# A change to a kernel

A Trainium2 kernel in Tile. Each change is traced through the code before it is run; then its result is given, and at the end why.

## The inputs

From the reference program:

~~~python
kernel_name = 'mk_adaln_ffn_d1_seqx_r4_c4f3bc'
~~~

The reference program's inputs, by name, type and shape:

~~~text
x: float32 [8, 256, 512]
cond_2048: float32 [8, 512]
L0_cond_W_ih: float32 [512, 1536]
L0_cond_W_hh: float32 [512, 1536]
L0_cond_b_ih: float32 [1536]
L0_cond_b_hh: float32 [1536]
L0_ffn_w_gate: float32 [512, 8]
L0_ffn_w_gate_up: float32 [8, 512, 512]
L0_ffn_w_down: float32 [8, 256, 512]
L0_ffn_w_sh_gate_up: float32 [512, 2048]
L0_ffn_w_sh_down: float32 [1024, 512]
~~~

## The kernel

This version passes the check below.

~~~python
from contextlib import ExitStack
import concourse.bass as bass
import concourse.tile as tile
from concourse import mybir
from concourse.masks import make_identity
from concourse._compat import with_exitstack
F32 = mybir.dt.float32
AF = mybir.ActivationFunctionType
ALU = mybir.AluOpType
AX = mybir.AxisListType
PSUM = bass.MemoryType.PSUM
P = 128
TS = 16
SC = 4
NS = 2
@with_exitstack
def kernel_body(
    ctx: ExitStack,
    tc: tile.TileContext,
    x: bass.AP,
    h0: bass.AP,
    w_ih: bass.AP,
    w_hh: bass.AP,
    b_ih: bass.AP,
    b_hh: bass.AP,
    w_gate: bass.AP,
    w_gate_up: bass.AP,
    w_down: bass.AP,
    w_sh_gate_up: bass.AP,
    w_sh_down: bass.AP,
    out: bass.AP,
):
    nc = tc.nc
    B, T, D = x.shape
    G3 = w_ih.shape[1]
    E = w_gate.shape[1]
    IM = w_down.shape[1]
    ISH = w_sh_down.shape[0]
    NQ = D // P
    NB = T // TS
    NSH = ISH // IM
    NU = E + NSH
    NF = IM // P
    assert B * TS == P and D == 512 and G3 == 3 * D and IM == 256 and ISH % IM == 0
    const = ctx.enter_context(tc.tile_pool(name="const", bufs=1))
    wts = ctx.enter_context(tc.tile_pool(name="wts", bufs=1))
    stream = ctx.enter_context(tc.tile_pool(name="stream", bufs=2))
    xpool = ctx.enter_context(tc.tile_pool(name="xpool", bufs=4))
    state = ctx.enter_context(tc.tile_pool(name="state", bufs=1))
    two = ctx.enter_context(tc.tile_pool(name="two", bufs=2))
    three = ctx.enter_context(tc.tile_pool(name="three", bufs=3))
    dram = ctx.enter_context(tc.tile_pool(name="dram", bufs=1, space=bass.MemoryType.DRAM))
    ps_gru = ctx.enter_context(tc.tile_pool(name="ps_gru", bufs=1, space=PSUM))
    ps_mm = ctx.enter_context(tc.tile_pool(name="ps_mm", bufs=3, space=PSUM))
    ps_t = ctx.enter_context(tc.tile_pool(name="ps_t", bufs=2, space=PSUM))
    ps_o = ctx.enter_context(tc.tile_pool(name="ps_o", bufs=1, space=PSUM))
    x_tiles = {}
    def load_x(k):
        xt = xpool.tile([P, D], F32, tag="x", name=f"x_{k}")
        for b in range(B):
            nc.sync.dma_start(xt[b * TS : (b + 1) * TS, :], x[b, k * TS : (k + 1) * TS, :])
        x_tiles[k] = xt
    def load_w_ih(g, k):
        t = stream.tile([P, NQ, D], F32, tag="stream", name=f"wih_{k}_{g}")
        nc.sync.dma_start(t, w_ih[:, g * D : (g + 1) * D].rearrange("(q p) n -> p q n", p=P))
        return t
    def load_w_sh(c, k):
        t = stream.tile([P, NQ, 2, IM], F32, tag="stream", name=f"wsh_{k}_{c}")
        src = w_sh_gate_up.rearrange("(q p) (two c f) -> p q two c f", p=P, two=2, f=IM)
        for two_i in range(2):
            nc.sync.dma_start(t[:, :, two_i, :], src[:, :, two_i, c, :])
        return t.rearrange("p q two f -> p q (two f)")
    load_x(0)
    bias = const.tile([P, G3], F32, name="bias")
    nc.gpsimd.dma_start(bias, b_ih.partition_broadcast(P))
    gi = const.tile([P, 4, 4, P], F32, name="gi")
    gi_dram = [dram.tile([P, 4, 4 * P], F32, name=f"gid_{i}") for i in range(2)]
    seeds = [const.tile([P, SC, 4 * P], F32, name=f"seeds_{i}") for i in range(NS)]
    for sd in seeds:
        nc.gpsimd.memset(sd, 0.0)
    bias_h = stream.tile([P, G3], F32, tag="stream", name="bias_h")
    nc.gpsimd.dma_start(bias_h, b_hh.partition_broadcast(P))
    h = state.tile([P, NQ, 32], F32, name="h")
    nc.vector.memset(h, 0.0)
    h0v = h0.rearrange("b (q j i) -> b j q i", q=NQ, j=4)
    for j in range(4):
        nc.gpsimd.dma_start(h[32 * j : 32 * j + B], h0v[:, j])
    whh = wts.tile([P, NQ, G3], F32, name="whh")
    for q in range(NQ):
        nc.scalar.dma_start(whh[:, q, :], w_hh[q * P : (q + 1) * P, :])
    wg = wts.tile([P, NQ, E], F32, name="wg")
    nc.scalar.dma_start(wg, w_gate.rearrange("(q p) e -> p q e", p=P))
    w_up, w_dn = [], []
    wshd = w_sh_down.rearrange("(c f p) n -> c p f n", p=P, f=NF)
    for u in range(NU):
        t = wts.tile([P, NF, D], F32, name=f"wdn_{u}")
        if u < E:
            wu = wts.tile([P, NQ, 2 * IM], F32, name=f"wup_{u}")
            nc.scalar.dma_start(wu, w_gate_up[u].rearrange("(q p) n -> p q n", p=P))
            w_up.append(wu)
            nc.scalar.dma_start(t, w_down[u].rearrange("(f p) n -> p f n", p=P))
        else:
            nc.scalar.dma_start(t, wshd[u - E])
        w_dn.append(t)
    ident = const.tile([P, P], F32, name="ident")
    make_identity(nc, ident)
    before = const.tile([P, E, E], F32, name="before")
    nc.vector.memset(before, 0.0)
    for e in range(1, E):
        nc.vector.memset(before[:, e, 0:e], 1.0)
    nc.vector.tensor_tensor(bias[:, 0 : 2 * D], bias[:, 0 : 2 * D], bias_h[:, 0 : 2 * D], ALU.add)
    nc.vector.tensor_copy(
        gi[:, :, 2, :].rearrange("p j (q i) -> p j q i", i=32),
        bias_h[:, 2 * D : G3].rearrange("p (q j i) -> p j q i", j=4, i=32),
    )
    banks = [ps_gru.tile([P, 4 * P], F32, name=f"gates_{i}") for i in range(2)]
    for ps in banks:
        nc.tensor.matmul(ps[:, 0 : 3 * P], seeds[0][:, 0, 0:P], bias[:, 0 : 3 * P], start=True, stop=True)
    xT_of = {}
    def transpose_x(k):
        ps = ps_t.tile([P, NQ, P], F32, tag="tp", name=f"xTp_{k}")
        for q in range(NQ):
            nc.tensor.transpose(ps[:, q, :], x_tiles[k][:, q * P : (q + 1) * P], ident)
        xT = two.tile([P, NQ, P], F32, tag="xT", name=f"xT_{k}", bufs=1)
        nc.scalar.copy(xT, ps)
        xT_of[k] = xT
    def project(k, g):
        w = load_w_ih(g, k)
        ps = ps_mm.tile([P, D], F32, tag="mm", name=f"gip_{k}_{g}")
        for q in range(NQ):
            nc.tensor.matmul(ps, xT_of[k][:, q, :], w[:, q, :], start=(q == 0), stop=(q == NQ - 1))
        nc.vector.tensor_tensor(
            gi[:, :, (0, 1, 3)[g], :].rearrange("p j (q i) -> p j q i", i=32),
            ps.rearrange("p (q j i) -> p j q i", j=4, i=32),
            bias[:, g * D : (g + 1) * D].rearrange("p (q j i) -> p j q i", j=4, i=32),
            ALU.add,
        )
        if g == 2:
            nc.sync.dma_start(
                gi_dram[k % 2].rearrange("p j n -> p (j n)"),
                gi.rearrange("p j a n -> p (j a n)"),
            )
    def load_seeds(c):
        k, o = divmod(c * SC, TS)
        src = gi_dram[k % 2].rearrange("(b t) j n -> b j t n", t=TS)
        for j in range(4):
            nc.sync.dma_start(seeds[c % NS][32 * j : 32 * j + B], src[:, j, o : o + SC, :])
    def open_gates(n):
        c, t = divmod(n, SC)
        nc.scalar.copy(banks[n % 2][:, 0 : 3 * P], seeds[c % NS][:, t, 0 : 3 * P])
    hT_of = {}
    def transpose_state(n):
        hT = two.tile([P, NQ, 32], F32, tag="hT", name=f"hT_{n}")
        nc.vector.transpose(
            hT.rearrange("p q b -> p (q b)"), h.rearrange("p q i -> p (q i)")
        )
        hT_of[n] = hT
    whh_v = whh.rearrange("p q (a j i) -> p q a j i", j=4, i=32)
    hc_of = {}
    def step(n):
        k, t = divmod(n, TS)
        ps = banks[n % 2]
        c, ts = divmod(n, SC)
        hT = hT_of.pop(n)
        for q in range(NQ):
            for j in range(4):
                nc.tensor.matmul(
                    ps[32 * j : 32 * (j + 1), 0 : 3 * P].rearrange("p (a i) -> p a i", i=32),
                    hT[:, q, :],
                    whh_v[:, q, :, j, :],
                    start=False,
                    stop=(q == NQ - 1),
                    skip_group_check=True,
                )
        hf = h.rearrange("p q i -> p (q i)")
        rz = state.tile([P, 2 * P], F32, tag="rz", name=f"rz_{n}")
        nc.scalar.activation(rz, ps[:, 0 : 2 * P], AF.Sigmoid)
        nt = state.tile([P, P], F32, tag="nt", name=f"nt_{n}")
        nc.vector.tensor_tensor(nt, ps[:, 2 * P : 3 * P], rz[:, 0:P], ALU.mult)
        nc.vector.tensor_tensor(nt, seeds[c % NS][:, ts, 3 * P : 4 * P], nt, ALU.add)
        nn = state.tile([P, P], F32, tag="nn", name=f"nn_{n}")
        nc.scalar.activation(nn, nt, AF.Tanh)
        if n + 1 < T:
            open_gates(n + 1)
        omz = state.tile([P, P], F32, tag="omz", name=f"omz_{n}")
        nc.vector.tensor_scalar(omz, rz[:, P : 2 * P], -1.0, 1.0, ALU.mult, ALU.add)
        zh = state.tile([P, P], F32, tag="zh", name=f"zh_{n}")
        nc.vector.tensor_tensor(zh, rz[:, P : 2 * P], hf, ALU.mult)
        nc.vector.tensor_tensor(nn, omz, nn, ALU.mult)
        nc.vector.tensor_tensor(hf, nn, zh, ALU.add)
        transpose_state(n + 1)
        if t == 0:
            hc_of[k] = two.tile([P, NQ, P], F32, tag="hc", name=f"hc_{k}")
        nc.gpsimd.tensor_copy(
            hc_of[k].rearrange("p q (b t) -> p q b t", t=TS)[:, :, :, t],
            hT_of[n + 1][:, :, 0:B],
        )
    comb_of = {}
    def route(k):
        hc = hc_of[k]
        ps = ps_mm.tile([P, E], F32, tag="mm", name=f"lgp_{k}")
        for q in range(NQ):
            nc.tensor.matmul(ps, hc[:, q, :], wg[:, q, :], start=(q == 0), stop=(q == NQ - 1))
        lg = two.tile([P, E], F32, tag="lg", name=f"lg_{k}")
        nc.scalar.copy(lg, ps)
        of_j = lg.unsqueeze(1).broadcast_to([P, E, E])
        of_e = lg.unsqueeze(2).broadcast_to([P, E, E])
        gt = two.tile([P, E, E], F32, tag="gt", name=f"gt_{k}", bufs=1)
        eq = two.tile([P, E, E], F32, tag="eq", name=f"eq_{k}", bufs=1)
        nc.vector.tensor_tensor(gt, of_j, of_e, ALU.is_gt)
        nc.vector.tensor_tensor(eq, of_j, of_e, ALU.is_equal)
        nc.vector.tensor_tensor(eq, eq, before, ALU.mult)
        nc.vector.tensor_tensor(gt, gt, eq, ALU.add)
        rank = two.tile([P, E], F32, tag="rank", name=f"rank_{k}")
        nc.vector.tensor_reduce(rank, gt, AX.X, ALU.add)
        first = two.tile([P, E], F32, tag="first", name=f"first_{k}")
        second = two.tile([P, E], F32, tag="second", name=f"second_{k}")
        nc.vector.tensor_scalar(first, rank, 0.0, None, ALU.is_equal)
        nc.vector.tensor_scalar(second, rank, 1.0, None, ALU.is_equal)
        gap8 = two.tile([P, E], F32, tag="gap8", name=f"gap8_{k}")
        nc.vector.tensor_tensor(gap8, first, second, ALU.subtract)
        nc.vector.tensor_tensor(gap8, gap8, lg, ALU.mult)
        gap = two.tile([P, 1], F32, tag="gap", name=f"gap_{k}")
        nc.vector.tensor_reduce(gap, gap8, AX.X, ALU.add)
        w2 = two.tile([P, 2], F32, tag="w2", name=f"w2_{k}")
        nc.scalar.activation(w2[:, 0:1], gap, AF.Sigmoid)
        nc.scalar.activation(w2[:, 1:2], gap, AF.Sigmoid, scale=-1.0)
        comb = two.tile([P, E], F32, tag="comb", name=f"comb_{k}")
        nc.vector.tensor_scalar(comb, first, w2[:, 0:1], None, ALU.mult)
        nc.vector.scalar_tensor_tensor(comb, second, w2[:, 1:2], comb, ALU.mult, ALU.add)
        comb_of[k] = comb
    po_of = {}
    def unit_stages(k, order, u):
        box = {}
        def up():
            w = w_up[u] if u < E else load_w_sh(u - E, k)
            hc = hc_of[k]
            ps = ps_mm.tile([P, 2 * IM], F32, tag="mm", name=f"gu_{k}_{u}")
            for q in range(NQ):
                nc.tensor.matmul(ps, hc[:, q, :], w[:, q, :], start=(q == 0), stop=(q == NQ - 1))
            act = three.tile([P, IM], F32, tag="act", name=f"act_{k}_{u}")
            nc.scalar.activation(act, ps[:, 0:IM], AF.Sigmoid)
            if u < E:
                nc.vector.scalar_tensor_tensor(
                    act, ps[:, 0:IM], comb_of[k][:, u : u + 1], act, ALU.mult, ALU.mult
                )
            else:
                nc.vector.tensor_tensor(act, ps[:, 0:IM], act, ALU.mult)
            nc.vector.tensor_tensor(act, ps[:, IM : 2 * IM], act, ALU.mult)
            box["act"] = act
        def turn():
            ps = ps_t.tile([P, NF, P], F32, tag="tp", name=f"actTp_{k}_{u}")
            for f in range(NF):
                nc.tensor.transpose(ps[:, f, :], box["act"][:, f * P : (f + 1) * P], ident)
            actT = two.tile([P, NF, P], F32, tag="actT", name=f"actT_{k}_{u}")
            nc.scalar.copy(actT, ps)
            box["actT"] = actT
        def down():
            if order == 0:
                po_of[k] = ps_o.tile([P, D], F32, tag="po", name=f"po_{k}")
            for f in range(NF):
                nc.tensor.matmul(
                    po_of[k],
                    box["actT"][:, f, :],
                    w_dn[u][:, f, :],
                    start=(order == 0 and f == 0),
                    stop=(order == NU - 1 and f == NF - 1),
                )
            if order == NU - 1:
                xt = x_tiles.pop(k)
                nc.vector.tensor_tensor(xt, po_of.pop(k), xt, ALU.add)
                for b in range(B):
                    nc.gpsimd.dma_start(
                        out[b, k * TS : (k + 1) * TS, :], xt[b * TS : (b + 1) * TS, :]
                    )
        return up, turn, down
    waiting = []
    def advance(stages=None):
        if stages is not None:
            waiting.append(list(stages))
        for w in waiting:
            w.pop(0)()
        waiting[:] = [w for w in waiting if w]
    ffn_order = [E, 0, 1, E + 1, 2, 3, E + 2, 4, 5, E + 3, 6, 7]
    def window_units(k):
        ffn = []
        if k > 0:
            ffn = [unit_stages(k - 1, o, u) for o, u in enumerate(ffn_order)]
        if k + 1 < NB:
            for g, at in zip(range(3), (2, 5, 8)):
                ffn.insert(min(at, len(ffn)), (lambda g=g: project(k + 1, g),))
        return ffn
    transpose_x(0)
    for g in range(3):
        project(0, g)
    load_x(1)
    transpose_state(0)
    for c in range(NS):
        load_seeds(c)
    open_gates(0)
    for k in range(NB + 1):
        units = window_units(k)
        if k < NB:
            for t in range(TS):
                n = k * TS + t
                step(n)
                if (n + 1) % SC == 0 and (n + 1) // SC + NS - 1 < T // SC:
                    load_seeds((n + 1) // SC + NS - 1)
                if t == 0:
                    if k + 1 < NB:
                        transpose_x(k + 1)
                    if k > 0:
                        route(k - 1)
                if t == TS // 2 and k + 2 < NB:
                    load_x(k + 2)
                advance(units.pop(0) if units else None)
        else:
            route(k - 1)
            while units or waiting:
                advance(units.pop(0) if units else None)
_INS = [
    "x", "cond_2048", "L0_cond_W_ih", "L0_cond_W_hh", "L0_cond_b_ih", "L0_cond_b_hh",
    "L0_ffn_w_gate", "L0_ffn_w_gate_up", "L0_ffn_w_down", "L0_ffn_w_sh_gate_up", "L0_ffn_w_sh_down",
]
_OUTS = [((8, 256, 512), "float32")]
def kernel(**inputs):
    import numpy as _np
    import concourse.bacc as _bacc
    import concourse.tile as _tile
    from concourse import mybir as _mybir
    from concourse.bass_utils import run_bass_kernel_spmd as _run
    nc = _bacc.Bacc("TRN2", target_bir_lowering=False, num_devices=1)
    arrays, args = {}, []
    for name in _INS:
        a = _np.ascontiguousarray(inputs[name])
        arrays[f"in_{name}_dram"] = a
        args.append(nc.dram_tensor(f"in_{name}_dram", a.shape, _mybir.dt.from_np(a.dtype), kind="ExternalInput").ap())
    for i, (shape, dtype) in enumerate(_OUTS):
        dt = _mybir.dt.from_np(_np.dtype(dtype))
        args.append(nc.dram_tensor(f"out_{i}_dram", shape, dt, kind="ExternalOutput").ap())
    with _tile.TileContext(nc) as tc:
        kernel_body(tc, *args)
    r = _run(nc, [arrays], core_ids=[0])
    return r.results[0]["out_0_dram"]
~~~

## The check

Each version is built for the chip and then run in the instruction-level simulator with its race detector on. The run must end, and the outputs must be finite and agree with the reference within bounds. A version can fail by a data race, a semaphore race, a deadlock, NaN or inf, wrong values, a read of memory that it has not written, or a refusal by the build. The simulator fills memory that was never written with NaN and refuses most reads of bytes that still belong to an earlier tile. Tile gives a tile its slot at its first write; tiles of one tag take their slots in the order in which the code first writes them, while other ready work may be reordered; a deadlock over slots is found when the kernel is built.

## Change 1, to the kernel above

~~~diff
--- before.py
+++ after.py
@@ -1,10 +1,12 @@
+from collections import deque
 from contextlib import ExitStack
 import concourse.bass as bass
 import concourse.tile as tile
 from concourse import mybir
-from concourse.masks import make_identity
+from concourse.masks import make_identity, make_upper_triangular
 from concourse._compat import with_exitstack
 F32 = mybir.dt.float32
+I32 = mybir.dt.int32
 AF = mybir.ActivationFunctionType
 ALU = mybir.AluOpType
 AX = mybir.AxisListType
@@ -13,6 +15,7 @@
 TS = 16
 SC = 4
 NS = 2
+WINDOWS = (5, 5, 5)
 @with_exitstack
 def kernel_body(
     ctx: ExitStack,
@@ -39,46 +42,49 @@
     NQ = D // P
     NB = T // TS
     NSH = ISH // IM
-    NU = E + NSH
     NF = IM // P
     assert B * TS == P and D == 512 and G3 == 3 * D and IM == 256 and ISH % IM == 0
+    ends = [sum(WINDOWS[: w + 1]) for w in range(len(WINDOWS))]
+    assert ends[-1] < NB
+    WT = max(WINDOWS) * P
+    NT = (2 * WT - E) // P + E
+    NM = WT // P
+    n_tiles = [(2 * w * P - E) // P + E for w in WINDOWS]
+    def window_of(k):
+        return next((w for w, e in enumerate(ends) if k < e), None)
     const = ctx.enter_context(tc.tile_pool(name="const", bufs=1))
     wts = ctx.enter_context(tc.tile_pool(name="wts", bufs=1))
-    stream = ctx.enter_context(tc.tile_pool(name="stream", bufs=2))
-    xpool = ctx.enter_context(tc.tile_pool(name="xpool", bufs=4))
+    up_pool = ctx.enter_context(tc.tile_pool(name="up", bufs=2))
+    down_pool = ctx.enter_context(tc.tile_pool(name="down", bufs=3))
+    xpool = ctx.enter_context(tc.tile_pool(name="xpool", bufs=5))
+    one = ctx.enter_context(tc.tile_pool(name="one", bufs=1))
     state = ctx.enter_context(tc.tile_pool(name="state", bufs=1))
     two = ctx.enter_context(tc.tile_pool(name="two", bufs=2))
     three = ctx.enter_context(tc.tile_pool(name="three", bufs=3))
+    kept = ctx.enter_context(tc.tile_pool(name="kept", bufs=2 * max(WINDOWS) + 2))
     dram = ctx.enter_context(tc.tile_pool(name="dram", bufs=1, space=bass.MemoryType.DRAM))
+    dram2 = ctx.enter_context(tc.tile_pool(name="dram2", bufs=2, space=bass.MemoryType.DRAM))
     ps_gru = ctx.enter_context(tc.tile_pool(name="ps_gru", bufs=1, space=PSUM))
     ps_mm = ctx.enter_context(tc.tile_pool(name="ps_mm", bufs=3, space=PSUM))
     ps_t = ctx.enter_context(tc.tile_pool(name="ps_t", bufs=2, space=PSUM))
     ps_o = ctx.enter_context(tc.tile_pool(name="ps_o", bufs=1, space=PSUM))
+    ctx.enter_context(tc.manual_schedule())
     x_tiles = {}
     def load_x(k):
         xt = xpool.tile([P, D], F32, tag="x", name=f"x_{k}")
         for b in range(B):
             nc.sync.dma_start(xt[b * TS : (b + 1) * TS, :], x[b, k * TS : (k + 1) * TS, :])
         x_tiles[k] = xt
-    def load_w_ih(g, k):
-        t = stream.tile([P, NQ, D], F32, tag="stream", name=f"wih_{k}_{g}")
-        nc.sync.dma_start(t, w_ih[:, g * D : (g + 1) * D].rearrange("(q p) n -> p q n", p=P))
-        return t
-    def load_w_sh(c, k):
-        t = stream.tile([P, NQ, 2, IM], F32, tag="stream", name=f"wsh_{k}_{c}")
-        src = w_sh_gate_up.rearrange("(q p) (two c f) -> p q two c f", p=P, two=2, f=IM)
-        for two_i in range(2):
-            nc.sync.dma_start(t[:, :, two_i, :], src[:, :, two_i, c, :])
-        return t.rearrange("p q two f -> p q (two f)")
     load_x(0)
+    wih = wts.tile([P, NQ, G3], F32, name="wih")
+    for g in range(3):
+        nc.sync.dma_start(
+            wih[:, :, g * D : (g + 1) * D],
+            w_ih[:, g * D : (g + 1) * D].rearrange("(q p) n -> p q n", p=P),
+        )
     bias = const.tile([P, G3], F32, name="bias")
     nc.gpsimd.dma_start(bias, b_ih.partition_broadcast(P))
-    gi = const.tile([P, 4, 4, P], F32, name="gi")
-    gi_dram = [dram.tile([P, 4, 4 * P], F32, name=f"gid_{i}") for i in range(2)]
-    seeds = [const.tile([P, SC, 4 * P], F32, name=f"seeds_{i}") for i in range(NS)]
-    for sd in seeds:
-        nc.gpsimd.memset(sd, 0.0)
-    bias_h = stream.tile([P, G3], F32, tag="stream", name="bias_h")
+    bias_h = up_pool.tile([P, G3], F32, tag="wu", name="bias_h")
     nc.gpsimd.dma_start(bias_h, b_hh.partition_broadcast(P))
     h = state.tile([P, NQ, 32], F32, name="h")
     nc.vector.memset(h, 0.0)
@@ -87,35 +93,61 @@
         nc.gpsimd.dma_start(h[32 * j : 32 * j + B], h0v[:, j])
     whh = wts.tile([P, NQ, G3], F32, name="whh")
     for q in range(NQ):
-        nc.scalar.dma_start(whh[:, q, :], w_hh[q * P : (q + 1) * P, :])
+        nc.sync.dma_start(whh[:, q, :], w_hh[q * P : (q + 1) * P, :])
+    load_x(1)
     wg = wts.tile([P, NQ, E], F32, name="wg")
-    nc.scalar.dma_start(wg, w_gate.rearrange("(q p) e -> p q e", p=P))
-    w_up, w_dn = [], []
-    wshd = w_sh_down.rearrange("(c f p) n -> c p f n", p=P, f=NF)
-    for u in range(NU):
-        t = wts.tile([P, NF, D], F32, name=f"wdn_{u}")
-        if u < E:
-            wu = wts.tile([P, NQ, 2 * IM], F32, name=f"wup_{u}")
-            nc.scalar.dma_start(wu, w_gate_up[u].rearrange("(q p) n -> p q n", p=P))
-            w_up.append(wu)
-            nc.scalar.dma_start(t, w_down[u].rearrange("(f p) n -> p f n", p=P))
-        else:
-            nc.scalar.dma_start(t, wshd[u - E])
-        w_dn.append(t)
+    wsu = [wts.tile([P, NQ, 2, IM], F32, name=f"wsu_{c}") for c in range(NSH)]
+    wsd = [wts.tile([P, NF, D], F32, name=f"wsd_{c}") for c in range(NSH)]
+    def load_shared():
+        nc.sync.dma_start(wg, w_gate.rearrange("(q p) e -> p q e", p=P))
+        up = w_sh_gate_up.rearrange("(q p) (two c f) -> p q two c f", p=P, two=2, f=IM)
+        down = w_sh_down.rearrange("(c f p) n -> c p f n", p=P, f=NF)
+        for c in range(NSH):
+            for two_i in range(2):
+                nc.sync.dma_start(wsu[c][:, :, two_i, :], up[:, :, two_i, c, :])
+            nc.sync.dma_start(wsd[c], down[c])
     ident = const.tile([P, P], F32, name="ident")
     make_identity(nc, ident)
+    tri = const.tile([P, P], F32, name="tri")
+    make_upper_triangular(nc, tri, val=1.0, diag=False)
+    ones = const.tile([P, P], F32, name="ones")
+    nc.gpsimd.memset(ones, 1.0)
     before = const.tile([P, E, E], F32, name="before")
-    nc.vector.memset(before, 0.0)
-    for e in range(1, E):
-        nc.vector.memset(before[:, e, 0:e], 1.0)
-    nc.vector.tensor_tensor(bias[:, 0 : 2 * D], bias[:, 0 : 2 * D], bias_h[:, 0 : 2 * D], ALU.add)
+    upto = const.tile([P, E, E], F32, name="upto")
+    nc.gpsimd.memset(before, 0.0)
+    nc.gpsimd.memset(upto, 0.0)
+    for e in range(E):
+        if e:
+            nc.gpsimd.memset(before[:, e, 0:e], 1.0)
+        nc.gpsimd.memset(upto[:, e, 0 : e + 1], 1.0)
+    def counting(name, step, n, channel=0):
+        i = const.tile([P, n], I32, name=f"{name}_i")
+        nc.gpsimd.iota(i, [[step, n]], base=0, channel_multiplier=channel)
+        f = const.tile([P, n], F32, name=name)
+        nc.vector.tensor_copy(f, i)
+        return f
+    part = counting("part", 0, 1, channel=1)
+    first_row = counting("first_row", WT, E)
+    tile_no = counting("tile_no", 1, NT)
+    tile_row = counting("tile_row", P, NT)
+    full = counting("full", P, NM)
+    seeds = [const.tile([P, SC, 4 * P], F32, name=f"seeds_{i}") for i in range(NS)]
+    for sd in seeds:
+        nc.gpsimd.memset(sd, 0.0)
+    gi = const.tile([P, 4, 4, P], F32, name="gi")
+    gi_dram = [dram.tile([P, 4, 4 * P], F32, name=f"gid_{i}") for i in range(2)]
+    nc.vector.tensor_tensor(
+        bias[:, 0 : 2 * D], bias[:, 0 : 2 * D], bias_h[:, 0 : 2 * D], ALU.add
+    )
     nc.vector.tensor_copy(
         gi[:, :, 2, :].rearrange("p j (q i) -> p j q i", i=32),
         bias_h[:, 2 * D : G3].rearrange("p (q j i) -> p j q i", j=4, i=32),
     )
     banks = [ps_gru.tile([P, 4 * P], F32, name=f"gates_{i}") for i in range(2)]
     for ps in banks:
-        nc.tensor.matmul(ps[:, 0 : 3 * P], seeds[0][:, 0, 0:P], bias[:, 0 : 3 * P], start=True, stop=True)
+        nc.tensor.matmul(
+            ps[:, 0 : 3 * P], seeds[0][:, 0, 0:P], bias[:, 0 : 3 * P], start=True, stop=True
+        )
     xT_of = {}
     def transpose_x(k):
         ps = ps_t.tile([P, NQ, P], F32, tag="tp", name=f"xTp_{k}")
@@ -125,23 +157,37 @@
         nc.scalar.copy(xT, ps)
         xT_of[k] = xT
     def project(k, g):
-        w = load_w_ih(g, k)
-        ps = ps_mm.tile([P, D], F32, tag="mm", name=f"gip_{k}_{g}")
-        for q in range(NQ):
-            nc.tensor.matmul(ps, xT_of[k][:, q, :], w[:, q, :], start=(q == 0), stop=(q == NQ - 1))
-        nc.vector.tensor_tensor(
-            gi[:, :, (0, 1, 3)[g], :].rearrange("p j (q i) -> p j q i", i=32),
-            ps.rearrange("p (q j i) -> p j q i", j=4, i=32),
-            bias[:, g * D : (g + 1) * D].rearrange("p (q j i) -> p j q i", j=4, i=32),
-            ALU.add,
-        )
-        if g == 2:
-            nc.sync.dma_start(
-                gi_dram[k % 2].rearrange("p j n -> p (j n)"),
-                gi.rearrange("p j a n -> p (j a n)"),
+        box = {}
+        def piece(q):
+            if q == 0:
+                box["ps"] = ps_mm.tile([P, D], F32, tag="mm", name=f"gip_{k}_{g}")
+            ps = box["ps"]
+            nc.tensor.matmul(
+                ps,
+                xT_of[k][:, q, :],
+                wih[:, q, g * D : (g + 1) * D],
+                start=(q == 0),
+                stop=(q == NQ - 1),
             )
+            if q < NQ - 1:
+                return
+            nc.vector.tensor_tensor(
+                gi[:, :, (0, 1, 3)[g], :].rearrange("p j (q i) -> p j q i", i=32),
+                ps.rearrange("p (q j i) -> p j q i", j=4, i=32),
+                bias[:, g * D : (g + 1) * D].rearrange("p (q j i) -> p j q i", j=4, i=32),
+                ALU.add,
+            )
+            if g == 2:
+                nc.sync.dma_start(
+                    gi_dram[k % 2].rearrange("p j n -> p (j n)"),
+                    gi.rearrange("p j a n -> p (j a n)"),
+                )
+                projected.add(k)
+        return [(MM, lambda q=q: piece(q)) for q in range(NQ)]
+    projected = set()
     def load_seeds(c):
         k, o = divmod(c * SC, TS)
+        assert k in projected
         src = gi_dram[k % 2].rearrange("(b t) j n -> b j t n", t=TS)
         for j in range(4):
             nc.sync.dma_start(seeds[c % NS][32 * j : 32 * j + B], src[:, j, o : o + SC, :])
@@ -150,17 +196,15 @@
         nc.scalar.copy(banks[n % 2][:, 0 : 3 * P], seeds[c % NS][:, t, 0 : 3 * P])
     hT_of = {}
     def transpose_state(n):
-        hT = two.tile([P, NQ, 32], F32, tag="hT", name=f"hT_{n}")
-        nc.vector.transpose(
-            hT.rearrange("p q b -> p (q b)"), h.rearrange("p q i -> p (q i)")
-        )
+        hT = three.tile([P, NQ, 32], F32, tag="hT", name=f"hT_{n}")
+        nc.vector.transpose(hT.rearrange("p q b -> p (q b)"), h.rearrange("p q i -> p (q i)"))
         hT_of[n] = hT
     whh_v = whh.rearrange("p q (a j i) -> p q a j i", j=4, i=32)
     hc_of = {}
     def step(n):
         k, t = divmod(n, TS)
+        c, ts = divmod(n, SC)
         ps = banks[n % 2]
-        c, ts = divmod(n, SC)
         hT = hT_of.pop(n)
         for q in range(NQ):
             for j in range(4):
@@ -195,8 +239,9 @@
             hc_of[k].rearrange("p q (b t) -> p q b t", t=TS)[:, :, :, t],
             hT_of[n + 1][:, :, 0:B],
         )
-    comb_of = {}
-    def route(k):
+    MM, TR = 0.86, 0.12
+    chosen, weight_of, comb_of, slots_of, count_of, rows_of = {}, {}, {}, {}, {}, {}
+    def choose(k):
         hc = hc_of[k]
         ps = ps_mm.tile([P, E], F32, tag="mm", name=f"lgp_{k}")
         for q in range(NQ):
@@ -213,111 +258,380 @@
         nc.vector.tensor_tensor(gt, gt, eq, ALU.add)
         rank = two.tile([P, E], F32, tag="rank", name=f"rank_{k}")
         nc.vector.tensor_reduce(rank, gt, AX.X, ALU.add)
-        first = two.tile([P, E], F32, tag="first", name=f"first_{k}")
-        second = two.tile([P, E], F32, tag="second", name=f"second_{k}")
-        nc.vector.tensor_scalar(first, rank, 0.0, None, ALU.is_equal)
-        nc.vector.tensor_scalar(second, rank, 1.0, None, ALU.is_equal)
+        ch = two.tile([P, 2, E], F32, tag="ch", name=f"ch_{k}")
+        for i in range(2):
+            nc.vector.tensor_scalar(ch[:, i, :], rank, float(i), None, ALU.is_equal)
+        chosen[k] = ch
         gap8 = two.tile([P, E], F32, tag="gap8", name=f"gap8_{k}")
-        nc.vector.tensor_tensor(gap8, first, second, ALU.subtract)
+        nc.vector.tensor_tensor(gap8, ch[:, 0, :], ch[:, 1, :], ALU.subtract)
         nc.vector.tensor_tensor(gap8, gap8, lg, ALU.mult)
         gap = two.tile([P, 1], F32, tag="gap", name=f"gap_{k}")
         nc.vector.tensor_reduce(gap, gap8, AX.X, ALU.add)
-        w2 = two.tile([P, 2], F32, tag="w2", name=f"w2_{k}")
+        w2 = kept.tile([P, 2], F32, tag="w2", name=f"w2_{k}")
         nc.scalar.activation(w2[:, 0:1], gap, AF.Sigmoid)
         nc.scalar.activation(w2[:, 1:2], gap, AF.Sigmoid, scale=-1.0)
-        comb = two.tile([P, E], F32, tag="comb", name=f"comb_{k}")
-        nc.vector.tensor_scalar(comb, first, w2[:, 0:1], None, ALU.mult)
-        nc.vector.scalar_tensor_tensor(comb, second, w2[:, 1:2], comb, ALU.mult, ALU.add)
+        weight_of[k] = w2
+    def combine_weights(k):
+        ch, w2 = chosen.pop(k), weight_of.pop(k)
+        comb = two.tile([P, E], F32, tag="comb", name=f"comb_{k}", bufs=1)
+        nc.vector.tensor_scalar(comb, ch[:, 0, :], w2[:, 0:1], None, ALU.mult)
+        nc.vector.scalar_tensor_tensor(comb, ch[:, 1, :], w2[:, 1:2], comb, ALU.mult, ALU.add)
         comb_of[k] = comb
-    po_of = {}
-    def unit_stages(k, order, u):
-        box = {}
-        def up():
-            w = w_up[u] if u < E else load_w_sh(u - E, k)
-            hc = hc_of[k]
-            ps = ps_mm.tile([P, 2 * IM], F32, tag="mm", name=f"gu_{k}_{u}")
-            for q in range(NQ):
-                nc.tensor.matmul(ps, hc[:, q, :], w[:, q, :], start=(q == 0), stop=(q == NQ - 1))
-            act = three.tile([P, IM], F32, tag="act", name=f"act_{k}_{u}")
-            nc.scalar.activation(act, ps[:, 0:IM], AF.Sigmoid)
-            if u < E:
-                nc.vector.scalar_tensor_tensor(
-                    act, ps[:, 0:IM], comb_of[k][:, u : u + 1], act, ALU.mult, ALU.mult
-                )
-            else:
-                nc.vector.tensor_tensor(act, ps[:, 0:IM], act, ALU.mult)
+    def give_rows(k):
+        w = window_of(k)
+        ch = chosen.pop(k)
+        any_ = two.tile([P, E], F32, tag="any", name=f"any_{k}")
+        nc.vector.tensor_tensor(any_, ch[:, 0, :], ch[:, 1, :], ALU.add)
+        new = w not in count_of
+        if new:
+            count_of[w] = two.tile([P, E], F32, tag="count", name=f"count_{w}")
+            rows_of[w] = dram2.tile([E * WT + P, D], F32, tag="rows", name=f"rows_{w}")
+        ps = ps_mm.tile([P, E], F32, tag="mm", name=f"posp_{k}")
+        nc.tensor.matmul(ps, tri, any_, start=True, stop=new)
+        if not new:
+            nc.tensor.matmul(ps, ones, count_of[w], start=False, stop=True)
+        row = two.tile([P, E], F32, tag="row", name=f"row_{k}")
+        nc.vector.tensor_tensor(row, ps, first_row, ALU.add)
+        nc.vector.tensor_tensor(ch, ch, row.unsqueeze(1).broadcast_to([P, 2, E]), ALU.mult)
+        slf = two.tile([P, 2], F32, tag="slf", name=f"slf_{k}")
+        nc.vector.tensor_reduce(slf, ch, AX.X, ALU.add)
+        sl = kept.tile([P, 2], I32, tag="sl", name=f"sl_{k}")
+        nc.vector.tensor_copy(sl, slf)
+        slots_of[k] = sl
+        if new:
+            nc.vector.tensor_copy(count_of[w], any_)
+        else:
+            nc.vector.tensor_tensor(count_of[w], count_of[w], any_, ALU.add)
+    def send_rows(k):
+        hc = hc_of[k]
+        ps = ps_t.tile([P, D], F32, tag="tp", name=f"hrp_{k}")
+        for q in range(NQ):
+            nc.tensor.transpose(ps[:, q * P : (q + 1) * P], hc[:, q, :], ident)
+        hr = one.tile([P, NQ, P], F32, tag="hr", name=f"hr_{k}")
+        nc.scalar.copy(hr, ps.rearrange("t (p q) -> t q p", q=NQ))
+        for i in range(2):
+            nc.gpsimd.indirect_dma_start(
+                out=rows_of[window_of(k)][:, :],
+                out_offset=bass.IndirectOffsetOnAxis(ap=slots_of[k][:, i : i + 1], axis=0),
+                in_=hr.rearrange("t q p -> t (q p)"),
+                in_offset=None,
+            )
+    index_of = {}
+    def lay_tiles(w):
+        ps = ps_mm.tile([P, E], F32, tag="mm", name=f"cntp_{w}")
+        nc.tensor.matmul(ps, ones, count_of[w], start=True, stop=True)
+        more = two.tile([P, E, NM], F32, tag="more", name=f"more_{w}", bufs=1)
+        cnt = two.tile([P, E], F32, tag="cnt", name=f"cnt_{w}", bufs=1)
+        nc.vector.tensor_copy(cnt, ps)
+        nc.vector.tensor_tensor(
+            more,
+            cnt.unsqueeze(2).broadcast_to([P, E, NM]),
+            full.unsqueeze(1).broadcast_to([P, E, NM]),
+            ALU.is_gt,
+        )
+        nt = two.tile([P, E], F32, tag="nte", name=f"nte_{w}", bufs=1)
+        nc.vector.tensor_reduce(nt, more, AX.X, ALU.add)
+        ee = two.tile([P, E, E], F32, tag="ee", name=f"ee_{w}", bufs=1)
+        nc.vector.tensor_tensor(ee, upto, nt.unsqueeze(1).broadcast_to([P, E, E]), ALU.mult)
+        cum = two.tile([P, E], F32, tag="cum", name=f"cum_{w}", bufs=1)
+        nc.vector.tensor_reduce(cum, ee, AX.X, ALU.add)
+        past = two.tile([P, NT, E], F32, tag="past", name=f"past_{w}", bufs=1)
+        nc.vector.tensor_tensor(
+            past,
+            cum.unsqueeze(1).broadcast_to([P, NT, E]),
+            tile_no.unsqueeze(2).broadcast_to([P, NT, E]),
+            ALU.is_le,
+        )
+        ex = two.tile([P, NT], F32, tag="ex", name=f"ex_{w}", bufs=1)
+        nc.vector.tensor_reduce(ex, past, AX.X, ALU.add)
+        nc.vector.tensor_tensor(past, past, nt.unsqueeze(1).broadcast_to([P, NT, E]), ALU.mult)
+        rw = two.tile([P, NT], F32, tag="rw", name=f"rw_{w}", bufs=1)
+        nc.vector.tensor_reduce(rw, past, AX.X, ALU.add)
+        nc.vector.scalar_tensor_tensor(rw, rw, -float(P), tile_row, ALU.mult, ALU.add)
+        nc.vector.scalar_tensor_tensor(rw, ex, float(WT), rw, ALU.mult, ALU.add)
+        nc.vector.tensor_scalar(rw, rw, float(E * WT), part, ALU.min, ALU.add)
+        nc.vector.tensor_scalar(ex, ex, float(E - 1), float(P), ALU.min, ALU.mult)
+        nc.vector.tensor_scalar(ex, ex, part, None, ALU.add)
+        ix = two.tile([P, 2, NT], I32, tag="ix", name=f"ix_{w}")
+        nc.vector.tensor_copy(ix[:, 0, :], rw)
+        nc.vector.tensor_copy(ix[:, 1, :], ex)
+        index_of[w] = ix
+    rows_up = w_gate_up.rearrange("e (p q) n -> (e p) (q n)", q=NQ)
+    rows_down = w_down.rearrange("e (p f) n -> (e p) (f n)", f=NF)
+    po_of, results_of = {}, {}
+    def gated(ps, act, box, weight=None):
+        nc.scalar.activation(act, ps[:, 0:IM], AF.Sigmoid)
+        if weight is None:
+            nc.vector.tensor_tensor(act, ps[:, 0:IM], act, ALU.mult)
+        else:
+            nc.vector.scalar_tensor_tensor(act, ps[:, 0:IM], weight, act, ALU.mult, ALU.mult)
+        if box.get("turned"):
+            final = three.tile([P, IM], F32, tag="act2", name="act2", bufs=2)
+            nc.vector.tensor_tensor(
+                final.rearrange("t (f p) -> t p f", f=NF),
+                ps[:, IM : 2 * IM].rearrange("t (p f) -> t p f", f=NF),
+                act.rearrange("t (p f) -> t p f", f=NF),
+                ALU.mult,
+            )
+            box["act"] = final
+        else:
             nc.vector.tensor_tensor(act, ps[:, IM : 2 * IM], act, ALU.mult)
             box["act"] = act
+    def unit(name, box, lhs, w_up, w_down_, weight, done, before_=None):
+        def up(q):
+            if q == 0:
+                box["ps"] = ps_mm.tile([P, 2 * IM], F32, tag="mm", name=f"gu_{name}")
+            nc.tensor.matmul(box["ps"], lhs(q), w_up(q), start=(q == 0), stop=(q == NQ - 1))
+            if q == NQ - 1:
+                act = three.tile([P, IM], F32, tag="act", name=f"act_{name}")
+                gated(box["ps"], act, box, weight and weight())
         def turn():
-            ps = ps_t.tile([P, NF, P], F32, tag="tp", name=f"actTp_{k}_{u}")
+            ps = ps_t.tile([P, NF, P], F32, tag="tp", name=f"actTp_{name}")
             for f in range(NF):
                 nc.tensor.transpose(ps[:, f, :], box["act"][:, f * P : (f + 1) * P], ident)
-            actT = two.tile([P, NF, P], F32, tag="actT", name=f"actT_{k}_{u}")
+            actT = two.tile([P, NF, P], F32, tag="actT", name=f"actT_{name}")
             nc.scalar.copy(actT, ps)
             box["actT"] = actT
-        def down():
-            if order == 0:
+        def down(f):
+            done(f, box["actT"][:, f, :], w_down_(f))
+        return (
+            [(NQ * TR, before_)] if before_ else [],
+            [(MM, lambda q=q: up(q)) for q in range(NQ)],
+            [(NF * TR, turn)],
+            [(MM, lambda f=f: down(f)) for f in range(NF)],
+        )
+    def into_block(k, order, n):
+        def done(f, lhs, rhs):
+            if order == 0 and f == 0:
                 po_of[k] = ps_o.tile([P, D], F32, tag="po", name=f"po_{k}")
-            for f in range(NF):
-                nc.tensor.matmul(
-                    po_of[k],
-                    box["actT"][:, f, :],
-                    w_dn[u][:, f, :],
-                    start=(order == 0 and f == 0),
-                    stop=(order == NU - 1 and f == NF - 1),
-                )
-            if order == NU - 1:
+            last = order == n - 1 and f == NF - 1
+            nc.tensor.matmul(po_of[k], lhs, rhs, start=(order == 0 and f == 0), stop=last)
+            if last:
                 xt = x_tiles.pop(k)
                 nc.vector.tensor_tensor(xt, po_of.pop(k), xt, ALU.add)
-                for b in range(B):
-                    nc.gpsimd.dma_start(
-                        out[b, k * TS : (k + 1) * TS, :], xt[b * TS : (b + 1) * TS, :]
+                if window_of(k) is None:
+                    store(k, xt)
+                else:
+                    sum_dram[k] = dram.tile([P, D], F32, name=f"sum_{k}")
+                    nc.sync.dma_start(sum_dram[k][:, :], xt)
+        return done
+    sum_dram = {}
+    def store(k, xt):
+        for b in range(B):
+            nc.sync.dma_start(out[b, k * TS : (k + 1) * TS, :], xt[b * TS : (b + 1) * TS, :])
+    def shared_unit(k, c, n):
+        return unit(
+            f"s{c}_{k}",
+            {},
+            lambda q: hc_of[k][:, q, :],
+            lambda q: wsu[c][:, q].rearrange("p two f -> p (two f)"),
+            lambda f: wsd[c][:, f, :],
+            None,
+            into_block(k, c, n),
+        )
+    def dense_unit(k, e, n):
+        box = {}
+        def fetch():
+            box["wu"] = up_pool.tile([P, NQ, 2 * IM], F32, tag="wu", name=f"wue_{e}")
+            box["wd"] = down_pool.tile([P, NF, D], F32, tag="wd", name=f"wde_{e}")
+            nc.sync.dma_start(box["wu"], w_gate_up[e].rearrange("(q p) n -> p q n", p=P))
+            nc.sync.dma_start(box["wd"], w_down[e].rearrange("(f p) n -> p f n", p=P))
+        fetches.append((box, fetch))
+        return unit(
+            f"e{e}_{k}",
+            box,
+            lambda q: hc_of[k][:, q, :],
+            lambda q: box["wu"][:, q, :],
+            lambda f: box["wd"][:, f, :],
+            lambda: comb_of[k][:, e : e + 1],
+            into_block(k, NSH + e, n),
+            before_=lambda: next_fetch(box),
+        )
+    fetches = deque()
+    def next_fetch(box=None):
+        if box is None:
+            fetched = [b for b, _ in fetches if "wu" in b]
+            if not fetches or fetched:
+                return
+            fetches[0][1]()
+            return
+        while fetches and fetches[0][0] is not box:
+            raise AssertionError("order of units")
+        fetches.popleft()
+        if fetches:
+            fetches[0][1]()
+    def tile_unit(w, i):
+        box = {"turned": True}
+        def fetch():
+            ix = index_of[w]
+            box["xr"] = three.tile([P, D], F32, tag="xr", name=f"xr_{w}_{i}")
+            box["wu"] = up_pool.tile([P, NQ, 2 * IM], F32, tag="wu", name=f"wut_{w}_{i}")
+            box["wd"] = down_pool.tile([P, NF, D], F32, tag="wd", name=f"wdt_{w}_{i}")
+            for dst, src, at in (
+                (box["xr"], rows_of[w][:, :], ix[:, 0, i : i + 1]),
+                (box["wu"].rearrange("p q n -> p (q n)"), rows_up, ix[:, 1, i : i + 1]),
+                (box["wd"].rearrange("p f n -> p (f n)"), rows_down, ix[:, 1, i : i + 1]),
+            ):
+                nc.gpsimd.indirect_dma_start(
+                    out=dst,
+                    out_offset=None,
+                    in_=src,
+                    in_offset=bass.IndirectOffsetOnAxis(ap=at, axis=0),
+                )
+        def before_():
+            ps = ps_t.tile([P, NQ, P], F32, tag="tp", name=f"xrTp_{w}_{i}")
+            for q in range(NQ):
+                nc.tensor.transpose(ps[:, q, :], box["xr"][:, q * P : (q + 1) * P], ident)
+            xrT = one.tile([P, NQ, P], F32, tag="xrT", name=f"xrT_{w}_{i}")
+            nc.scalar.copy(xrT, ps)
+            box["xrT"] = xrT
+            next_fetch(box)
+        def done(f, lhs, rhs):
+            if f == 0:
+                box["y"] = ps_mm.tile([P, D], F32, tag="mm", name=f"yp_{w}_{i}")
+            nc.tensor.matmul(box["y"], lhs, rhs, start=(f == 0), stop=(f == NF - 1))
+            if f == NF - 1:
+                y = one.tile([P, D], F32, tag="y", name=f"y_{w}_{i}")
+                nc.vector.tensor_copy(y, box["y"])
+                if w not in results_of:
+                    results_of[w] = dram2.tile(
+                        [E * WT + P, D], F32, tag="results", name=f"results_{w}"
                     )
-        return up, turn, down
-    waiting = []
-    def advance(stages=None):
+                nc.gpsimd.indirect_dma_start(
+                    out=results_of[w][:, :],
+                    out_offset=bass.IndirectOffsetOnAxis(
+                        ap=index_of[w][:, 0, i : i + 1], axis=0
+                    ),
+                    in_=y,
+                    in_offset=None,
+                )
+        fetches.append((box, fetch))
+        return unit(
+            f"t{i}_{w}",
+            box,
+            lambda q: box["xrT"][:, q, :],
+            lambda q: box["wu"][:, q, :],
+            lambda f: box["wd"][:, f, :],
+            None,
+            done,
+            before_=before_,
+        )
+    def collect(k):
+        box = {}
+        def gather():
+            box["x"] = two.tile([P, D], F32, tag="sum", name=f"sumx_{k}")
+            nc.sync.dma_start(box["x"], sum_dram[k][:, :])
+            for i in range(2):
+                box[i] = one.tile([P, D], F32, tag=f"got{i}", name=f"got{i}_{k}")
+                nc.gpsimd.indirect_dma_start(
+                    out=box[i],
+                    out_offset=None,
+                    in_=results_of[window_of(k)][:, :],
+                    in_offset=bass.IndirectOffsetOnAxis(ap=slots_of[k][:, i : i + 1], axis=0),
+                )
+        def add():
+            xt, w2 = box["x"], weight_of.pop(k)
+            for i in range(2):
+                nc.vector.scalar_tensor_tensor(
+                    xt, box[i], w2[:, i : i + 1], xt, ALU.mult, ALU.add
+                )
+            store(k, xt)
+        return gather, add
+    queue = deque()
+    pipe = []
+    def feed(stages):
+        for u in list(pipe):
+            queue.extend(u.pop(0))
+            if not u:
+                pipe.remove(u)
         if stages is not None:
-            waiting.append(list(stages))
-        for w in waiting:
-            w.pop(0)()
-        waiting[:] = [w for w in waiting if w]
-    ffn_order = [E, 0, 1, E + 1, 2, 3, E + 2, 4, 5, E + 3, 6, 7]
-    def window_units(k):
-        ffn = []
-        if k > 0:
-            ffn = [unit_stages(k - 1, o, u) for o, u in enumerate(ffn_order)]
-        if k + 1 < NB:
-            for g, at in zip(range(3), (2, 5, 8)):
-                ffn.insert(min(at, len(ffn)), (lambda g=g: project(k + 1, g),))
-        return ffn
+            before_, up, turn, down = stages
+            queue.extend(before_)
+            queue.extend(up)
+            pipe.append([turn, down])
+    def fill():
+        while queue:
+            queue.popleft()[1]()
+    later = deque()
+    def then(work):
+        queue.append((0.0, work))
     transpose_x(0)
     for g in range(3):
-        project(0, g)
-    load_x(1)
+        for _, work in project(0, g):
+            work()
     transpose_state(0)
     for c in range(NS):
         load_seeds(c)
     open_gates(0)
-    for k in range(NB + 1):
-        units = window_units(k)
-        if k < NB:
-            for t in range(TS):
-                n = k * TS + t
-                step(n)
-                if (n + 1) % SC == 0 and (n + 1) // SC + NS - 1 < T // SC:
-                    load_seeds((n + 1) // SC + NS - 1)
-                if t == 0:
-                    if k + 1 < NB:
-                        transpose_x(k + 1)
-                    if k > 0:
-                        route(k - 1)
-                if t == TS // 2 and k + 2 < NB:
-                    load_x(k + 2)
-                advance(units.pop(0) if units else None)
-        else:
-            route(k - 1)
-            while units or waiting:
-                advance(units.pop(0) if units else None)
+    load_shared()
+    tiles = deque()
+    for k in range(NB):
+        if k + 1 < NB:
+            queue.append((NQ * TR, lambda k=k: transpose_x(k + 1)))
+        if k > 0:
+            queue.append((0.3, lambda k=k: choose(k - 1)))
+            queue.append((0.2, lambda k=k: give_rows(k - 1)))
+            queue.append((NQ * TR, lambda k=k: send_rows(k - 1)))
+        opens = k in ends
+        if opens:
+            w = ends.index(k)
+            queue.append((0.1, lambda w=w: lay_tiles(w)))
+            last = k + (WINDOWS[w + 1] if w + 1 < len(WINDOWS) else 1)
+            assert not tiles
+            tiles.extend(tile_unit(w, i) for i in range(n_tiles[w]))
+            dense = [dense_unit(NB - 1, e, NSH + E) for e in range(E)] if last == NB else []
+        n_now = -(-len(tiles) // (last - k)) if tiles else 0
+        mine = [tiles.popleft() for _ in range(n_now)]
+        others = [project(k + 1, g) for g in range(3)] if k + 1 < NB else []
+        if k > 0:
+            others += [shared_unit(k - 1, c, NSH) for c in range(NSH)]
+        order = []
+        for n, u in enumerate(others):
+            order.append(u)
+            upto_now = (n + 1) * len(mine) // len(others)
+            if not opens:
+                order += mine[sum(any(o is m for m in mine) for o in order) : upto_now]
+        if opens:
+            order += mine
+        for u in order:
+            if opens and u is others[-1]:
+                then(next_fetch)
+            if isinstance(u, list):
+                queue.extend(u)
+            else:
+                feed(u)
+        if mine and not tiles:
+            for _ in range(2):
+                feed(None)
+            for kk in range(ends[w] - WINDOWS[w], ends[w]):
+                then(lambda kk=kk: later.extend(collect(kk)))
+        total = sum(cost for cost, _ in queue)
+        done = 0.0
+        for t in range(TS):
+            n = k * TS + t
+            step(n)
+            if (n + 1) % SC == 0 and (n + 1) // SC + NS - 1 < T // SC:
+                load_seeds((n + 1) // SC + NS - 1)
+            if t == TS // 2 and k + 2 < NB:
+                load_x(k + 2)
+            if later:
+                later.popleft()()
+            target = total * min(1.0, (t + 1) / (TS if k else TS - SC - 1))
+            while queue and done < target:
+                cost, work = queue.popleft()
+                work()
+                done += cost
+        fill()
+    k = NB - 1
+    choose(k)
+    combine_weights(k)
+    next_fetch()
+    for u in [*(shared_unit(k, c, NSH + E) for c in range(NSH)), *dense, None, None]:
+        if later:
+            later.popleft()()
+        feed(u)
+        fill()
+    assert not later and not fetches and not pipe
 _INS = [
     "x", "cond_2048", "L0_cond_W_ih", "L0_cond_W_hh", "L0_cond_b_ih", "L0_cond_b_hh",
     "L0_ffn_w_gate", "L0_ffn_w_gate_up", "L0_ffn_w_down", "L0_ffn_w_sh_gate_up", "L0_ffn_w_sh_down",
~~~

### Trace

1. The diff, in order.
   - Imports, `I32` and `WINDOWS = (5, 5, 5)` are added.
   - The constants become `ends=[5,10,15]`, `WT=640`, `NT=17`, `NM=5`.
   - Pool `stream` goes. Pools `up` (2), `down` (3), `one` (1), `kept` (12) and `dram2` (2) come, and `xpool` goes from 4 to 5. `manual_schedule` is entered.
   - `wih` and `wsu` become resident. Expert weights are fetched per unit instead.
   - `tri`, `ones`, `upto` and five iota tables are added.
   - `project` is split into pieces. `hT` gets three slots.
   - `route` becomes `choose`, `combine_weights`, `give_rows`, `send_rows` and `lay_tiles`.
   - Tile, shared and dense units, `collect`, a work queue and a new main loop are added.

2. PSUM: do the banks still fit? `ps_gru` holds 2, `mm` 3, `tp` 2, `po` 1, which makes 8 banks of 2 KiB. The largest tile of `mm` and of `tp` is 512 fp32, one bank. This closes.

3. Queue order: can `hc` (two slots) block? `hc_{k+1}` is first written at t=0 of block k+1 and needs `hc_{k-1}` released. Its last readers are `shared_unit(k - 1, ...)` up pieces and `send_rows(k-1)`. All of them are drained by `fill()` at the end of block k. The turn and down stages carried over read `act` and `actT`, not `hc`. This closes.

4. `po` (one slot): the last down of block k-1 is queued two feeds after its up. The first down of the next block comes after it, since `pipe` keeps order. `x` (five slots): `load_x(k+2)` at t=8 finds at most x_{k-1} to x_{k+1} live, plus x_{k-2}, which is drained early in the block. This closes.

5. `w2` and `sl` (twelve slots): window 0 fills k=0..4. Its collects are queued at the end of block 9 and run one per step, ten pops. By block 10, `choose(9)` is the tenth allocation, and `choose(11)` comes a block later. No wrap reaches a live tile.

6. Fetch chain: `then(next_fetch)` at k=5 runs after `lay_tiles(0)`, so `index_of[0]` exists. Each `before_` pops its own box and fetches the next. At k=15 the dense boxes follow the 17 tiles, so the last tile's `before_` fetches dense 0. The final `next_fetch()` sees "wu" and returns. The tail makes 4+8+2=14 pops for at most 10 entries of `later`, so `not later` holds.

7. Slots: 5 blocks make 1280 choices. The full count of tiles is at most (1280-8)//128+8=17, equal to `n_tiles`. Row = position + e·640, position below 640, so every index is below 5120. Dummy tiles use rows 5120..5247 of a 5248-row tile, in bounds. Expert rows are clamped by `E - 1`, times 128, plus `part`, at most 1023.

8. Layout: `hr[t,q,p] = ps[t,4p+q]`, and `rows_up` uses `(p q)` with q innermost, so xr slice q pairs with weight slice q. `act2` is permuted likewise for `(p f)`. The values agree.

9. Who writes the rows that `xr` gathers? `send_rows` writes only rows of chosen tokens. An expert whose count is not a multiple of 128 leaves the rest of its last tile unwritten. Rows 5120 and up of `rows_{w}` are never written at all, and no memset of `rows` exists. `xr` therefore carries unwritten DRAM bytes into `nc.tensor.transpose` against `ident`. If that path multiplies, NaN times 0 reaches valid columns. This is a run-time fault at the earliest, so it would come after the build.

10. SBUF space, near the limit, is added in bytes per partition, each tile padded to 32 bytes.
    - const: bias 6144; ident, tri, ones 1536; before, upto 512; seeds 16384; gi 8192; iota tables 64+64+192+192+64=576. Sum 33344.
    - wts: wih 24576, whh 24576, wg 128, wsu 4×8192=32768, wsd 4×4096=16384. Sum 98432, running 131776.
    - up 2×8192=16384, running 148160. down 3×4096=12288, running 160448. x 5×2048=10240, running 170688.
    - one: hr, xrT, y, got0, got1 = 10240, running 180928.
    - state: 512+1024+4×512=3584, running 184512.
    - two, large: xT 2048, hc 4096, actT 2048, sum 4096 = 12288.
    - two, small from `choose`, `combine_weights` and `give_rows`: lg 64, gt 256, eq 256, rank 64, ch 128, gap8 64, gap 64, comb 32, any 64, count 64, row 64, slf 64 = 1184.
    - two, small from `lay_tiles`: more 160, cnt 32, nte 32, ee 256, cum 32, past 544, ex 96, rw 96, ix 320 = 1568. Running 199552.
    - three: hT 1536, act 3072, act2 2048, xr 6144 = 12800, running 212352.
    - kept: w2 12×32=384, sl 384 = 768, total 213120.

11. The limit: by the Trainium skill's page on SBUF, 224 KiB less 16 KiB of descriptor scratch leaves about 208 KiB, which is 212992. The new total is 128 bytes above. The same sum for the passing kernel is const 31488, wts 139392, stream 16384, x 8192, state 3584, two 10240, three 3072 = 212352, which is below 212992. The counting method is consistent with the passing build. The margin is small and rests on the 32-byte padding of the 24 tiny `kept` slots.

12. Operands: the GpSimd memsets, iotas and indirect DMAs touch SBUF and DRAM only. VectorE reads at most one PSUM input per instruction. Nothing illegal appears there.

13. Weighing: a refusal for space at build would be met first, on every schedule. Behind it stands the gather of unwritten `rows`, which would appear as NaN or an unwritten read if the build fits. The forecast is a build refusal, with the thin margin as its doubt.

Verdict before the run: the build refuses it (chance of passing: 30 in 100).

### Result

The version was refused by the build.

~~~text
ValueError: Not enough space for pool "kept" with 0.75 kb per partition, max_allocated=0 in MemoryType.SB. There was 0.46875 kb per partition left
  Pool allocated at kernel.py:64
  line 656, in kernel: kernel_body(tc, *args)
~~~

## Trying a fix

Steps 10 and 11 found this shortage. The message's 0.75 kb is their 768 bytes for "kept"; its 0.46875 kb left is 480 bytes, so 288 bytes are missing, slightly more than the 128 counted. `xr` holds a third slot of 2048 bytes that the one-ahead fetch never needs: `wu` has two.

~~~diff
--- before.py
+++ after.py
@@ -465,5 +465,5 @@
         def fetch():
             ix = index_of[w]
-            box["xr"] = three.tile([P, D], F32, tag="xr", name=f"xr_{w}_{i}")
+            box["xr"] = three.tile([P, D], F32, tag="xr", name=f"xr_{w}_{i}", bufs=2)
             box["wu"] = up_pool.tile([P, NQ, 2 * IM], F32, tag="wu", name=f"wut_{w}_{i}")
             box["wd"] = down_pool.tile([P, NF, D], F32, tag="wd", name=f"wdt_{w}_{i}")
~~~

Two `xr` slots free 2048 bytes against 288 missing. The fetch of tile i+1 follows the transposes of `xr` i in `before_`, and the slot it takes was last read one unit earlier, so no wait closes a cycle. The hidden risk is step 9: unwritten `rows` enter the transpose. If the transpose only moves data, NaN stays in token rows that no `collect` reads; if it multiplies, or the read itself is refused, the run fails. Chance of passing: 62 in 100.

The patched version produced NaN or inf.

~~~text
NonfiniteError: rows_0_913 has 44544 nan elements, 67.96875% of the runs that the gather moves
~~~

### A second try, on top of the first

The first try was right but bared the fault of step 9: the build now fits. `rows_0` hands a gather 44544 NaN elements; at 512 per row that is 87 of 128 rows, the stated 67.96875%. In that tile `send_rows` had written only 41 rows, those of chosen tokens. `lay_tiles` rounds every expert up to whole tiles and sends surplus tiles to rows 5120 to 5247, which no scatter names. So `rows_of[w] = dram2.tile(...)` hands out memory that `xr` reads before anything fills it. A repair here can make every row finite before the first scatter. Zeroing afterwards would lose tokens, and clearing `xr` would be overwritten by the gather. Two DRAM tiles zeroed once, used by `w % 2`, suffice: window 2 finds old finite rows. `results` needs nothing, since `collect` reads only chosen rows, which the tile units write.

~~~diff
--- before.py
+++ after.py
@@ -286,5 +286,5 @@
         if new:
             count_of[w] = two.tile([P, E], F32, tag="count", name=f"count_{w}")
-            rows_of[w] = dram2.tile([E * WT + P, D], F32, tag="rows", name=f"rows_{w}")
+            rows_of[w] = rows_dram[w % 2]
         ps = ps_mm.tile([P, E], F32, tag="mm", name=f"posp_{k}")
         nc.tensor.matmul(ps, tri, any_, start=True, stop=new)
@@ -565,4 +565,10 @@
     open_gates(0)
     load_shared()
+    rows_dram = [dram.tile([E * WT + P, D], F32, name=f"rows_{i}") for i in range(2)]
+    zero = three.tile([P, D], F32, tag="xr", name="zero", bufs=2)
+    nc.gpsimd.memset(zero, 0.0)
+    for rd in rows_dram:
+        for r in range(E * NM + 1):
+            nc.sync.dma_start(rd[r * P : (r + 1) * P, :], zero)
     tiles = deque()
     for k in range(NB):
~~~

E * NM + 1 is 41 blocks of 128, all 5248 rows, so no gather meets unwritten bytes. Old or zero rows feed only result rows that no token collects. `zero` borrows an `xr` slot, adding no SBUF, and is released long before `xr_0_0`. Window 2 scatters into the first tile after window 0's gathers have been issued, and Tile orders the reuse. What remains is a later fault that the NaN hid, in the scatters, the results or the dense tail. Chance of passing: 80 in 100.

The patched version passed the check.

The run confirms both patches together: the build fits and every gathered row is finite. The patched version was not run on a chip. This cures both faults. The change keeps its windows, routing and gathers, and gives up `xr`'s third slot and the `rows` allocation per window. It adds 82 DMAs on the sync queue ahead of block 0. The run does not test `bufs=2` against three slots.

## Why change 1 failed

Two rules decide this. First, the build reserves every pool for as long as it is open (here all to the end), each tag at its largest padded tile times its slots, and refuses a pool that exceeds what is left. The pools before "kept" sum to 212352 bytes per partition: const 33344, wts 98432, up 16384, down 12288, x 10240, one 10240, state 3584, two 15040, three 12800. With the bytes reported left that gives 212832, which is 160 under the 212992 of the Trainium skill's SBUF page; the printed lines do not name those 160. Before the change the sum fitted.

Second, an indirect gather, as this kernel issues it, reads each row its index names, whether or not a token owns it, and a fresh DRAM tile has had nothing written to it. The simulator objects at the gather itself, before any transpose. The kernel before the change had no such reads: it ran each expert densely on `hc` and scattered no rows.

On a chip. The build refuses this version, so no program exists and nothing reaches a chip.

The trace in hindsight. The forecast of a build refusal was right. Steps 10 and 11 decided it: the pool sums recount exactly, and the message confirms the space that "kept" asks for.

Step 11's "128 bytes above" is right as a subtraction from the nominal 212992. It is not the real overrun, which is 288, because 480 bytes were left and not 640.

Step 4 is false for blocks 2 to 4 in "drained early in the block": there the three projections are queued ahead of the first `feed`, so the last down of block k-2 runs about half way through, after `load_x(k + 2)`. Its conclusion stands, since five slots hold x_{k-2} to x_{k+2}.

Step 5 is false in "`choose(11)` comes a block later": it runs in block 12, two blocks after block 10. Its conclusion stands, since twelve slots first wrap at `choose(12)` in block 13.

Step 9 holds, and the run after the first try bore it out: unwritten rows reach `xr`. Its doubt, whether the transpose multiplies, was not reached, since the check stopped at the gather. The patched version zeroes all 5248 rows of both tiles, those from `E * WT` up included, and passes.

To carry over. When a change swaps resident weights for many new pools, add padded bytes times `bufs` for every tag and compare with the usable space, small index pools included. Expect a refusal for a total above the nominal limit. A total just below it is open: here the usable space was 160 bytes under the nominal limit, and the kernel before the change, 640 bytes under it, still fitted. When tiles are gathered by rounded-up index, check that every row an index can name has been written.
